# A change to a kernel

A Trainium2 kernel in Tile. Each change is traced through the code before it is run; then its result is given, and at the end why.

## The inputs

From the reference program:

~~~python
kernel_name = 'mk_adj_ffn_d1_adj_256_b60fc5'
~~~

The reference program's inputs, by name, type and shape:

~~~text
x: float32 [4096, 256]
adj: float32 [4096, 4096]
L0_gnn_neigh_W: float32 [256, 256]
L0_gnn_lin_W: float32 [256, 512]
L0_ffn_ln1_w: float32 [256]
L0_ffn_ln2_w: float32 [256]
L0_ffn_wq: float32 [256, 256]
L0_ffn_wk: float32 [128, 256]
L0_ffn_wv: float32 [128, 256]
L0_ffn_wo: float32 [256, 256]
L0_ffn_router_w: float32 [8, 256]
L0_ffn_w1: float32 [8, 682, 256]
L0_ffn_w2: float32 [8, 256, 682]
L0_ffn_w3: float32 [8, 682, 256]
~~~

## The kernel

This version passes the check below. Parts that the changes do not touch are left out, as marked.

~~~python
from contextlib import ExitStack
from itertools import cycle
import concourse.bass as bass
import concourse.tile as tile
from concourse import mybir
from concourse.masks import make_identity, make_causal_mask
from concourse._compat import with_exitstack
F32 = mybir.dt.float32
I32 = mybir.dt.int32
SP = mybir.EngineType.SP
AF = mybir.ActivationFunctionType
ALU = mybir.AluOpType
AX = mybir.AxisListType
PSUM = bass.MemoryType.PSUM
P = 128
N = 4096
C = 256
NB = 8
TB = 4
NH, NKV, HD = 4, 2, 64
HEAD_ORDER = (0, 2, 1, 3)
NE = 8
HID = 682
NF = 5
TAIL = HID - NF * P
T0 = 64
ORDER = (3, 0, 4, 1, 5, 2, 6, 7)
W13 = 2 * NF * P + P
Q = HD // 2
EPS_LN = 1e-5
EPS_RMS = 1e-6
LIMIT = 60.0
GR = 256
SM = 128
NA = -((NE * (GR - 1) - 2 * (N - 512)) // GR)
NW = -((NE * (GR - 1) - 2 * N) // GR)
NG = NW + (2 * N - NW * GR + NE * (SM - 1)) // SM
ALONE = 9
LAST = 3
RARE = 4
NM = NG - RARE
TURNS = list(range(ALONE)) + [
    g for _, g in sorted(
        ((g - first + 0.5) / (end - first), g)
        for first, end in ((ALONE, NW - LAST), (NW, NM)) for g in range(first, end)
    )
# ... lines 47 to 52 stand in the diff
    tc: tile.TileContext,
    x: bass.AP,
    adj: bass.AP,
    neigh_w: bass.AP,
    lin_t: bass.AP,
    wqkv: bass.AP,
    wo_t: bass.AP,
    router_t: bass.AP,
    ln1: bass.AP,
    ln2: bass.AP,
    w13: bass.AP,
    w2: bass.AP,
    cos: bass.AP,
    sin: bass.AP,
    out: bass.AP,
    left_over: bass.AP,
    rare_table: bass.AP,
    rare_mine: bass.AP,
):
    nc = tc.nc
    ctx.enter_context(tc.manual_schedule())
    const = ctx.enter_context(tc.tile_pool(name="const", bufs=1))
    ident = const.tile([P, P], F32, name="ident")
    make_identity(nc, ident)
    tri = const.tile([P, P], F32, name="tri")
    nc.gpsimd.memset(tri, 1.0)
    nc.gpsimd.affine_select(
        out=tri, in_=tri, pattern=[[1, P]], compare_op=ALU.is_gt, fill=0.0,
        base=0, channel_multiplier=-1,
    )
    ones = const.tile([P, P], F32, name="ones")
    nc.gpsimd.memset(ones, 1.0)
    run = [const.tile([P, NE], F32, name=f"run{b}") for b in range(NB + 1)]
    for e in range(NE):
        nc.gpsimd.memset(run[0][:, e : e + 1], float(e * REG))
# ... lines 88 to 99 left out
    cos_l = const.tile([P, TB, HD // 2], F32, name="cos_l")
    sin_l = const.tile([P, TB, HD // 2], F32, name="sin_l")
# ... lines 102 to 109 left out
    qT = [
# ... lines 111 to 125 left out
    def power(dst, src, scale, eps):
        nc.gpsimd.tensor_scalar(dst, src, scale, eps, op0=ALU.mult, op1=ALU.add)
        nc.gpsimd.tensor_tensor(dst, dst, half[:, 0 : dst.shape[1]], op=ALU.pow)
    BOTH = (1.0 + EPS_RMS, EPS_LN * EPS_RMS)
    def normed(dst, b, t, scale):
        nc.vector.tensor_scalar(
            dst, res[b][:, t, :], mv[b][:, t, 0:1], scale, op0=ALU.subtract, op1=ALU.mult
        )
    kv_scope = ExitStack()
    kvp = kv_scope.enter_context(tc.tile_pool(name="kv", bufs=1))
    kT = [kvp.tile([P, 512], F32, name=f"kT{b}") for b in range(NB)]
    vv = [kvp.tile([P, TB, NKV * HD], F32, name=f"vv{b}") for b in range(NB)]
    neighbours = [
        kT[NB - 1].rearrange("p (r i) -> p r i", r=2),
        vv[NB - 1].rearrange("p (r t) c -> p r (t c)", r=2),
# ... lines 141 to 147 left out
        for t, ps in enumerate(banks):
            for c in range(2):
                nc.tensor.matmul(
                    ps[:, 0 : C + 1], neighbours[c][:, r, t * P : (t + 1) * P], m_sb[:, c, :],
                    start=(c == 0), stop=(c == 1),
                )
        deg = pool.tile([P, 2], F32, tag="deg", name=f"deg_{b}_{r}")
        for t, ps in enumerate(banks):
            nc.vector.tensor_scalar_add(deg[:, t : t + 1], ps[:, C : C + 1], 1.0)
        nc.vector.reciprocal(deg, deg)
        for t, ps in enumerate(banks):
            x1 = res[b][:, 2 * r + t, :]
            nc.vector.scalar_tensor_tensor(
                x1, ps[:, 0:C], deg[:, t : t + 1], x1, op0=ALU.mult, op1=ALU.add
            )
    def ratio(pool, b):
        r = pool.tile([P, TB, 1], F32, tag="ratio", name=f"ratio_{b}", bufs=1)
        nc.vector.reciprocal(r, both[b])
        nc.vector.tensor_mul(r, r, rstd[b])
        return r
    def rotated(pool, b, t, hT, pj, ro, r2, cs, sn, unscale):
        for c in range(2):
            nc.tensor.matmul(
                pj[:, 0 : QK + NE], hT[:, c, t * P : (t + 1) * P], wqkv_sb[:, c, 0 : QK + NE],
                start=(c == 0), stop=(c == 1),
            )
        nc.scalar.activation(
            first_lg[b][:, t, :], pj[:, QK : QK + NE], AF.Copy, scale=unscale[:, t]
        )
        qk = pj[:, 0:QK].rearrange("p (h s d) -> p h s d", s=2, d=HD // 2)
        nc.vector.tensor_mul(
            ro.rearrange("p h s d -> p (h s) d"), qk.rearrange("p h s d -> p (h s) d"),
            cs.to_broadcast([P, 12, HD // 2]),
        )
        for s in range(2):
            nc.vector.tensor_mul(
                r2[:, :, s, :], qk[:, :, 1 - s, :], sn.to_broadcast([P, 6, HD // 2])
# ... lines 185 to 190 stand in the diff
        for c in range(2):
            nc.tensor.matmul(
                trf[:, 3, :], hT[:, c, t * P : (t + 1) * P], wqkv_sb[:, c, QK + NE :],
                start=(c == 0), stop=(c == 1),
            )
        for m in range(3):
# ... lines 197 to 203 stand in the diff
        tc.tile_pool(name="gs", bufs=1) as gs,
        tc.tile_pool(name="gx", bufs=2) as gx,
        tc.tile_pool(name="g_tr", bufs=2, space=PSUM) as p_tr,
        tc.tile_pool(name="g_pj", bufs=2, space=PSUM) as p_pj,
        tc.tile_pool(name="g_acc0", bufs=2, space=PSUM) as p_acc0,
        tc.tile_pool(name="g_acc1", bufs=2, space=PSUM) as p_acc1,
    ):
        blocks = {}
        def load_x(b):
            nc.sync.dma_start(res[b], x_blocks[b])
        def load(n):
            if n < NB * NB:
                blocks[n] = adjs.tile([P, TB, 512], F32, tag="a", name=f"a_{n // NB}_{n % NB}")
                nc.sync.dma_start(blocks[n], adj[n // NB, n % NB])
        for h in range(2):
            some = slice(h * TB // 2, (h + 1) * TB // 2)
            nc.sync.dma_start(res[0][:, some], x_blocks[0][:, some])
        wn_sb, l2_sb = qT[4][:, :, 0:C], qT[5][:, :, 0:C]
        nc.scalar.dma_start(wn_sb, neigh_w.rearrange("(c p) o -> p c o", p=P))
        nc.scalar.dma_start(l2_sb, lin_t[C : 2 * C, :].rearrange("(c p) o -> p c o", p=P))
        m_sb = gw.tile([P, 2, C + 1], F32, name="m_sb")
        l1_sb = qT[6][:, :, 0:C]
        nc.scalar.dma_start(l1_sb, lin_t[0:C, :].rearrange("(c p) o -> p c o", p=P))
        wn_less = kT[0].rearrange("p (c o) -> p c o", c=2)
        for n in range(2):
            load_x(1 + n)
            load(n)
        for b in range(3, 6):
            load_x(b)
        tables = {}
        def load_tables(b):
            if b < NB - 1:
                tables[b] = gx.tile([P, 2, 512], F32, tag="tables", name=f"tables_{b}", bufs=1)
            for k, (table, last_sb) in enumerate(((cos, cos_l), (sin, sin_l))):
# ... lines 238 to 252 left out
        def load_rest():
# ... lines 254 to 259 left out
            for j in range(2):
                nc.sync.dma_start(wo_sb[j * HD : (j + 1) * HD, :, 0:C], wo_h[j])
# ... lines 262 to 264 left out
        def scale_rest():
            for c in range(2):
                for at, end, ln in (
                    (0, QK, ln1_sb), (QK, QK + NE, ln2_sb), (QK + NE, 512 + NE, ln1_sb)
                ):
                    w = wqkv_sb[:, c, at:end]
                    nc.scalar.activation(w, w, AF.Copy, scale=ln[:, c : c + 1])
        def bounds():
            ps = p_pj.tile([P, 512], F32, tag="pj", name="p_bounds")
            gram = ps[:, 0 : 3 * HD].rearrange("p (m i) -> p m i", m=3)
            for m in range(3):
                for c in range(2):
                    for j in range(2):
                        head = wqkv_sb[:, c, m * P + j * HD : m * P + (j + 1) * HD]
                        nc.tensor.matmul(
                            gram[j * HD : (j + 1) * HD, m, :], head, head,
                            start=(c == 0), stop=(c == 1), skip_group_check=True,
                        )
            squares = gx.tile([P, HD], F32, tag="rot", name="squares", bufs=1)
# ... lines 284 to 287 left out
        def turn_wo():
            transposed_wo = qT[5][:, :, 0:C]
# ... lines 290 to 295 left out
            nc.scalar.copy(transposed_wo, tr.rearrange("p c j i -> p c (j i)"))
        def router_wo():
            transposed_wo = qT[5][:, :, 0:C]
            ps = p_pj.tile([P, 512], F32, tag="pj", name="p_wo")
# ... lines 300 to 305 left out
            nc.scalar.copy(
                wo_sb[:, :, C:], ps[:, 0 : 2 * NE].rearrange("p (j e) -> p j e", j=2)
            )
        def negate_weights():
            for k in range(2):
                nc.scalar.activation(
                    wn_less[:, k, :], wn_sb[:, k, :], AF.Identity,
                    bias=wn_sb[:, k, C - 1 : C], scale=-1.0,
# ... lines 314 to 316 left out
        def fold(c):
            pm = p_pj.tile([P, 512], F32, tag="pj", name=f"pm_{c}")
# ... lines 319 to 323 left out
            nc.scalar.activation(m_sb[:, c, 0:C], pm[:, :C], AF.Copy, scale=-1.0)
# ... lines 325 to 334 left out
        def transposed(src, dst):
            for h in range(2):
# ... lines 337 to 340 left out
                cols = slice(h * 2 * P, (h + 1) * 2 * P)
                nc.scalar.copy(dst[:, :, cols], tr.rearrange("p c t i -> p c (t i)"))
        turned = {}
        def scales_x(b, at_a_time=TB):
            for t in range(0, TB, at_a_time):
                some = slice(t, t + at_a_time)
                stats(gx, b, range(TB)[some])
                power(rstd[b][:, some], mv[b][:, some, 1:2], 1.0, EPS_LN)
# ... lines 349 to 354 left out
        def turned_x(b):
            turned[b] = qT[b % 4]
            transposed(lambda t, c: g[b][:, t // 2 * 2 + c, t % 2, :], turned[b])
        def halve_x(b):
            nc.scalar.copy(
# ... lines 360 to 368 left out
        sums_at = [
            (
                *(qT[NB - 1][:, c].rearrange("p (k i) -> p k i", k=2) for c in range(2)),
# ... lines 372 to 390 left out
        def features(b):
# ... lines 392 to 394 left out
            for h in range(2):
                pj = p_pj.tile([P, 2, C], F32, tag="pj", name=f"pf_{b}_{h}")
                for t in range(2):
                    for c in range(2):
                        at = (2 * h + t) * P
                        nc.tensor.matmul(
                            pj[:, t, :], fT[:, c, at : at + P], l1_sb[:, c, :],
# ... lines 402 to 404 left out
                nc.vector.tensor_add(x1, x1, pj)
        def aggregate(b, steps):
# ... lines 407 to 413 left out
            for jb in range(NB):
# ... lines 415 to 421 left out
                ):
# ... lines 423 to 430 left out
                    if i == 3:
                        if jb == NB - 1:
                            nc.scalar.copy(u2, p[1])
# ... lines 434 to 447 left out
        def turn_banks(b, r):
            return (
                p_pj.tile([P, 512], F32, tag="pj", name=f"ph_{b}_{r}"),
# ... lines 451 to 456 left out
        def qkv(b):
            made = {}
# ... lines 459 to 463 left out
            def norm():
                made["h0"] = [
                    t.rearrange("p (t c) -> p t c", t=2)
                    for t in (kT[b], vv[b].rearrange("p t c -> p (t c)"))
                ]
                for t in range(TB):
                    nc.vector.tensor_scalar(
                        in_order(made["h0"][t // 2][:, t % 2, :]), in_groups(res[b][:, t, :]),
                        mv[b][:, t, 0:1], both[b][:, t], op0=ALU.subtract, op1=ALU.mult,
                    )
                made["ratio"] = ratio(gx, b)
            def leave():
                for n, h0 in enumerate(made.pop("h0")):
                    nc.sync.dma_start(
                        turning[b % 2][n * 2 * P : (n + 1) * 2 * P].rearrange(
                            "(t p) c -> p t c", p=P
                        ),
                        h0,
                    )
            def fetch():
                made["z"] = qT_all[:, (b + 1) * 1024 : (b + 2) * 1024] if b + 2 < NB else last_z
                squares = turning[b % 2].rearrange("(m i) (g e) -> g i m e", i=Q, g=4)
                for n in range(4):
                    nc.sync.dma_start(
                        made["z"][n * Q : (n + 1) * Q].rearrange("p (m e) -> p m e", e=2 * Q),
                        squares[n],
                    )
            def turn():
                made["hT"] = qT[b]
                z = made.pop("z").rearrange("p (m c d) -> p c m d", c=2, d=Q)
                for c in range(2):
                    nc.vector.transpose(
                        qT[b][:, c, :].rearrange("p (m i) -> p m i", i=Q), z[:, c]
                    )
            def values_and_logits():
                for h in range(2):
                    pj = p_tr.tile([P, 2, 2, P], F32, tag="tr", name=f"pv_{b}_{h}")
                    pj = pj.rearrange("p c t i -> p c (t i)")
                    for i in range(2):
                        at = (2 * h + i) * P
                        for c in range(2):
                            nc.tensor.matmul(
# ... lines 506 to 512 stand in the diff
                            first_lg[b][:, t, :], pj[:, i, 0:NE], AF.Copy,
                            scale=made["ratio"][:, t],
                        )
            def turned_heads(ms):
                pjs = [p_pj.tile([P, 512], F32, tag="pj", name=f"pq_{b}_{m}") for m in ms]
                for m, pj in zip(ms, pjs):
                    for c in range(2):
                        nc.tensor.matmul(
                            pj, wqkv_sb[:, c, m * P : (m + 1) * P], made["hT"][:, c, :],
                            start=(c == 0), stop=(c == 1),
                        )
                for m, pj in zip(ms, pjs):
                    to = kT[b] if m == 2 else qT[b][:, m, :]
                    rot = gx.tile([P, 512], F32, tag="rot", name=f"rot_{b}_{m}", bufs=1)
                    nc.vector.tensor_mul(to, pj, tables[b][:, 0, :])
                    for n in range(4):
                        nc.scalar.activation(
                            rot[n * Q : (n + 1) * Q, :], pj[(n ^ 1) * Q : ((n ^ 1) + 1) * Q, :],
                            AF.Copy, scale=1.0 if n % 2 else -1.0,
                        )
                    nc.gpsimd.tensor_mul(rot, rot, tables[b][:, 1, :])
                    nc.gpsimd.tensor_add(to, to, rot)
            return [
                [scales, lambda: turn_tables(b)], [norm, leave], [],
                [values_and_logits, lambda: turned_heads((2,))], [lambda: turned_heads((0, 1))],
            ], {
                (2, "end"): [fetch], (2, "loaded"): [lambda: spread_tables(b)],
                (3, "end"): [turn],
            }
        scales_x(0, TB // 2)
        for t in range(TB):
            normed_x(0, t)
        idle = p_pj.tile([P, TB, P], F32, tag="pj", name="idle")
        negate_weights()
# ... lines 547 to 587 left out
        nc.scalar.copy(m_late, m_sb)
        load_tables(NB - 1)
    with (
        tc.tile_pool(name="sp", bufs=1) as sp,
        tc.tile_pool(name="eg", bufs=1) as eg,
        tc.tile_pool(name="ex", bufs=2) as ex,
        tc.tile_pool(name="ax", bufs=2) as ax,
        tc.tile_pool(name="a_y", bufs=1, space=PSUM) as p_y,
        tc.tile_pool(name="a_ms", bufs=1, space=PSUM) as p_ms,
    ):
        sc_scope, ctx_h = ExitStack(), ExitStack()
        p_sc0, p_sc1, p_sc2 = (
            sc_scope.enter_context(tc.tile_pool(name=f"a_sc{n}", bufs=bufs, space=PSUM))
# ... lines 601 to 611 left out
        def lend(b, region, after_slots):
            at = b * 1024
            room = {"res": res_all, "qT": qT_all, "late": late}[region][:, at : at + 1024]
            lent.append((slot_now[0] + after_slots, (region, b), room))
        def room_for_probs():
            for known in [k for k in lent if k[0] <= slot_now[0]]:
                lent.remove(known)
                if known[1] not in given_back:
                    ring.insert(0, known[2])
                    homes[id(known[2])] = known[1]
            room = ring.pop(0)
            ring.append(room)
            assert room_of.get(id(room)) not in probs
            return room
        homes, room_of = {}, {}
        lend(3, "late", 0)
        def give_back(keys):
            given_back.update(keys)
            ring[:] = [r for r in ring if homes.get(id(r)) not in given_back]
        p_sc = cycle((p_sc0, p_sc2, p_sc1))
        p_sa = cycle((p_sc0, p_sc2))
        y_banks = [
            pool.tile([P, 512], F32, tag=tag, name=name) for pool, tag, name in (
                (p_sc1, "sc", "y_first"), (p_sc1, "sc", "y_second"), (p_y, "y", "y_third"),
            )
        ]
        y_next = [0]
        def next_bank():
            y_next[0] += 1
            return y_banks[(y_next[0] - 1) % 3]
        def two_banks(name):
            return (
                p_ms.tile([P, 512], F32, tag="ms", name=name), y_banks[y_next[0] % 3],
            )
        latest = []
        def order_of(b):
            whole, (d0, *part) = range(TB * b), range(TB * b, TB * b + TB)
            if not b:
                return [d0, *part]
# ... lines 651 to 657 stand in the diff
        sum_rooms = [
            room.rearrange("p (j i) -> p j i", j=2)
            for room in (
                *(late[:, k * 1024 : (k + 1) * 1024] for k in (5, 4)),
                *(sum_all[:, k * 1024 : (k + 1) * 1024] for k in (0, 1)),
# ... lines 663 to 690 stand in the diff
            off = max(s - TB * b, 0) * P
            pt = probs[b, p, s]
            first, second = order_of(b)[0:2]
            if s == first:
                sums[b, p] = sum_rooms[(2 * ORDER.index(b) + p) % 4]
                if b == 0:
                    nc.vector.tensor_copy(sums[b, p], pt)
                return
            before = probs[b, p, first] if s == second and b else sums[b, p]
            nc.vector.tensor_add(
                sums[b, p][:, :, off:], before[:, :, off:], pt[:, :, : 512 - off]
            )
        def values(b, p, s):
            sb, i = divmod(s, TB)
            off = i * P if sb == b else 0
# ... lines 706 to 719 stand in the diff
            nc.scalar.copy(ys[b, p], first)
            nc.vector.tensor_add(ys[b, p], ys[b, p], second)
        def normalize_pair(b, p):
            den = p_ms.tile([P, 512], F32, tag="ms", name=f"dn_{b}_{p}")
            total = sums.pop((b, p))
            for j in range(2):
                nc.tensor.matmul(
                    den[j * HD : (j + 1) * HD, :], ones[:, 0:HD], total[:, j, :],
                    start=True, stop=True,
                )
            rden = ax.tile([P, 512], F32, tag="rden", name=f"rden_{b}_{p}")
            nc.scalar.copy(rden, den)
            nc.vector.reciprocal(rden, rden)
            nc.vector.tensor_mul(ys[b, p], ys[b, p], rden)
        def denominators(b):
            den = p_ms.tile([P, 512], F32, tag="ms", name=f"dn_{b}")
            for p in range(2):
                total = sums.pop((b, p))
                for j in range(2):
                    h = 2 * p + j
                    nc.tensor.matmul(
                        den[32 * h : 32 * (h + 1), :], ones[:, 0:32], total[:, j, :],
                        start=True, stop=True, skip_group_check=True, tile_position=(0, 32 * h),
                    )
            dens = ax.tile([P, 512], F32, tag="rden", name=f"dens_{b}")
            nc.scalar.copy(dens, den)
            narrow = ax.tile([P, 16], F32, tag="narrow", name=f"narrow_{b}")
            for h in range(NH):
                nc.sync.dma_start(
                    narrow[32 * h : 32 * (h + 1), :],
                    dens[32 * h : 32 * h + 1, :].rearrange("o (k i) -> o k i", i=16),
                )
            narrows[b] = narrow
        def inverted(b):
            narrow = narrows.pop(b)
            nc.vector.reciprocal(narrow, narrow)
            at = ORDER.index(b) % 2
# ... lines 757 to 759 left out
            for p in range(2):
                for j in range(2):
                    h = 2 * p + j
                    nc.sync.dma_start(
                        qT[b][j * HD : (j + 1) * HD, p, :],
                        inverses[at, h : h + 1, :].to_broadcast([HD, 512]),
                    )
        def normalize(b):
            for p in range(2):
                nc.vector.tensor_mul(ys[b, p], ys[b, p], qT[b][:, p, :])
# ... lines 770 to 794 left out
        def residual(b):
# ... lines 796 to 801 left out
            if b == ORDER[-1]:
                free(put, "first sums", "the tokens of the first groups are others")
                join(put, "last x")
        def squared(b, h):
            if h == 0:
                squares[b] = ax.tile([P, TB, 1], F32, tag="ss", name=f"ss_{b}")
            for t in range(2 * h, 2 * h + 2):
                nc.scalar.activation(
                    qT[b][:, 0, 0:C], flats[b][:, t, 0:C], AF.Square, accum_out=squares[b][:, t]
                )
            if h == 1:
                power(squares[b], squares[b], 1.0 / C, EPS_RMS)
                lend(b, "qT", 4)
# ... lines 815 to 825 left out
        def choose(b):
            pr = picks[b][1]
            nc.scalar.activation(pr, pr, AF.Exp)
# ... lines 829 to 858 left out
        def place(b):
            row = flats[b]
            oh1, oh2, m1, m2, den, took = chosen.pop(b)
            k = ORDER.index(b)
# ... lines 863 to 870 left out
            else:
                pls = two_banks(f"pl_{b}")
                for r in range(2):
                    some = slice(r * HP, (r + 1) * HP)
                    for i, w in ((0, tri), (1, ones)):
                        for h in range(2):
                            to = slice(h * HP, (h + 1) * HP)
                            nc.tensor.matmul(
                                pls[r][to, i * n : (i + 1) * n], w[some, to], flat[0][some],
# ... lines 880 to 904 left out
        def scaled(b, t):
# ... lines 906 to 908 left out
            nc.gpsimd.iota(
                row[:, t, C : C + 1].bitcast(I32), pattern=[[0, 1]],
                base=b * 512 + t * P, channel_multiplier=1,
# ... lines 912 to 917 left out
        def scatter(b, t, k):
# ... lines 919 to 929 left out
            if b == ORDER[-1]:
                free(put, "first reads", "the rows of the first groups are others")
# ... lines 932 to 983 left out
        def last_qkv():
            b, made = NB - 1, {}
            turning_l = tc.dram_tile([512, C], F32, name="turning_l")
            z = late[:, LATE_Z : LATE_Z + 1024]
            def norm():
# ... lines 989 to 994 left out
                made["ratio"] = ratio(ax, b)
# ... lines 996 to 1004 left out
            def turn():
                made["hT"] = qT[b]
                parts = z.rearrange("p (m c d) -> p c m d", c=2, d=Q)
                for c in range(2):
                    nc.vector.transpose(
                        qT[b][:, c, :].rearrange("p (m i) -> p m i", i=Q), parts[:, c]
                    )
            def rotate(t, pj):
                room = hTs[t % 2]
                ro, r2 = (
                    room.rearrange("p k i -> p (k i)")[:, k : k + 384].rearrange(
                        "p (h s d) -> p h s d", s=2, d=HD // 2
# ... lines 1017 to 1019 left out
                rotated(
                    ax, b, t, made["hT"], pj, ro, r2,
                    cos_l[:, t, None, :], sin_l[:, t, None, :], made["ratio"],
                )
                made[t] = ro
            def turn_heads(t, bank):
                tr = bank.rearrange("p (c t i) -> p c t i", c=2, t=2)
                heads(ax, b, t, made["hT"], made.pop(t), tr)
# ... lines 1028 to 1050 left out
        def guard():
            six = {}
            def first():
# ... lines 1054 to 1079 left out
            return [first], [None], [second]
        pad = eg.tile([P, ROW], F32, name="pad")
        nc.gpsimd.memset(pad, 0.0)
        nc.gpsimd.iota(
            pad[:, C : C + 1].bitcast(I32), pattern=[[0, 1]], base=N, channel_multiplier=1
        )
        nc.sync.dma_start(lists[NE * REG :, :], pad)
        def step_iota(name, n, first, step):
            t = eg.tile([P, n], F32, name=name)
            nc.gpsimd.iota(
                t, pattern=[[step, n]], base=first, channel_multiplier=0,
# ... lines 1091 to 1096 left out
        base = eg.tile([P, NE + 1], F32, name="base")
        nc.gpsimd.iota(
            base, pattern=[[REG, NE + 1]], base=0, channel_multiplier=0,
# ... lines 1100 to 1104 left out
        def make_table(b, whole, g0, n):
# ... lines 1106 to 1109 left out
            nc.vector.tensor_sub(left, run[b], base[:, 0:NE])
# ... lines 1111 to 1130 left out
            nc.vector.tensor_sub(skip, base[:, 1 : NE + 1], base[:, 0:NE])
# ... lines 1132 to 1136 left out
            skips = eg.tile([P, n, NE], F32, tag="skips", name="skips" + k)
            nc.vector.tensor_mul(skips, past, skip[:, None, :].to_broadcast([P, n, NE]))
            first = eg.tile([P, n, 1], F32, tag="first", name="first" + k)
            nc.vector.tensor_reduce(first, skips, AX.X, ALU.add)
            ff = first.rearrange("p g o -> p (g o)")
            nc.vector.scalar_tensor_tensor(
                ff, ff, base[:, 0:1], starts[size][:, 0:n], op0=ALU.add, op1=ALU.add
# ... lines 1144 to 1155 left out
            if whole:
# ... lines 1157 to 1159 left out
                nc.vector.scalar_tensor_tensor(
                    base[:, 0:NE], left, float(size), base[:, 0:NE], op0=ALU.mult, op1=ALU.add
# ... lines 1162 to 1176 left out
        def write_pads():
            for e in range(NE):
# ... lines 1179 to 1181 left out
                free(put, "first reads", "the rows of the first groups come before the list's end")
# ... lines 1183 to 1213 left out
        def loaded(i, get):
            if i < NA:
                free(get, "late writes", "the rows of the first groups are whole by then")
                join(get, "first reads")
# ... lines 1218 to 1258 left out
        def begin_inputs():
# ... lines 1260 to 1264 left out
            for h in range(n):
                nc.scalar.copy(in_groups(tokens[:, h]), in_order(listed[:, h]))
# ... lines 1267 to 1273 left out
            for c in range(2):
                nc.scalar.activation(
                    xT[:, c, :], tr[:, c].rearrange("p h i -> p (h i)"), AF.Copy,
                    scale=ln2_sb[:, c : c + 1],
# ... lines 1278 to 1287 left out
        def scale_inputs(k):
            xT = room_for_inputs(k)
            for c in range(2):
                nc.scalar.activation(
                    xT[:, c, :].rearrange("p (m i) -> p m i", i=Q), turned_of[k][:, c],
                    AF.Copy, scale=ln2_sb[:, c : c + 1],
# ... lines 1294 to 1318 left out
        def sums13(k):
# ... lines 1320 to 1326 left out
            for n, name in enumerate(("S1", "S2", "S4")):
                m[name] = rooms13[SPLIT13.index(k) % 2][:, n]
# ... lines 1329 to 1334 left out
        def sums_x(k, turned):
            xT = inputs_of[TURNS[k]]
            room = kT[6 + SPLIT13.index(k) % 2].rearrange("p (n i) -> p n i", n=4)
# ... lines 1338 to 1352 left out
        def hidden_seven(k, step, behind, pending=None):
# ... lines 1354 to 1356 left out
            room_x = (
                qT_all[:, 2 * (2 * W13) + W2 :] if SPLIT13.index(k) % 2
# ... lines 1359 to 1366 left out
            for n, (k0, k1) in enumerate(((0, NF - 1), (NF - 1, NF))):
                q = Part()
                q.chunks = range(k0, k1)
                q.rows = slice(k0, k1)
# ... lines 1371 to 1385 left out
            def product(q, bank, left, right, first=False):
                for n, c in enumerate(q.chunks):
                    nc.tensor.matmul(
                        bank[:, n, :], m[left][:, c, :], m[right],
                        start=first and n == 0, stop=True, skip_group_check=True,
                    )
            def copied(dst, q, bank):
                nc.scalar.copy(dst, bank[:, 0 : len(q.chunks), :])
# ... lines 1394 to 1462 left out
        def split(k, hT):
# ... lines 1464 to 1468 left out
            for n, s in enumerate(("S1", "S2", "S4")):
                m[s] = kT[SEVEN.index(k) % 2 * 3 + n][:, 0 : 3 * P].rearrange("p (j i) -> p j i", j=3)
# ... lines 1471 to 1477 left out
        def sums2(k):
# ... lines 1479 to 1485 left out
            for n, s in enumerate(("T1", "T2", "T4")):
                m[s] = vv[SEVEN.index(k) % 2 * 3 + n][:, 0:3, :]
# ... lines 1488 to 1493 left out
        def seven_products(k):
# ... lines 1495 to 1513 left out
            c = [vv[6 + k % 2].rearrange("p (r h) o -> p r h o", r=2)[:, r] for r in range(2)]
            u2 = u4 = c[0][:, 1]
            u3 = c[1][:, 1]
            nc.scalar.copy(u2, p[1])
# ... lines 1518 to 1525 left out
        def hidden(k, step=None, behind=None):
# ... lines 1527 to 1530 left out
            early = behind in turned_of
            if early:
                scale_inputs(behind)
            for q in range(0, NF + 1, 2):
# ... lines 1535 to 1561 left out
                if q == 0 and behind is not None:
                    for j in turns_in.pop(k, []):
                        turn(j)
                    if not early:
# ... lines 1566 to 1577 left out
        def combine(k):
# ... lines 1579 to 1598 left out
            def products(h):
                cols = slice(h * P, (h + 1) * P)
                for q in range(NF + 1):
                    nc.tensor.matmul(
                        ps[h if last else 0][:, h, :],
                        hT[:, q, cols], w2_sb[:, q, :], start=(q == 0), stop=(q == NF),
# ... lines 1605 to 1611 left out
            for h in range(n):
                if last:
                    products(h)
                if seven or n == 1:
                    nc.scalar.activation(
                        y[:, h, :],
                        done[h].rearrange("p h o -> p (h o)") if seven else ps[0][:, h, :],
                        AF.Copy, scale=gt[:, h],
# ... lines 1620 to 1635 left out
                if i < NA:
                    free(put, "last x", "the tokens of the first groups are others")
                    join(put, "first sums")
# ... lines 1639 to 1653 left out
        keys = [(b, p, s) for b in ORDER for p in range(2) for s in order_of(b)]
        PLACES = len(keys) // 2
        later = {}
        taken = {n // 2 for n, (b, p, s) in enumerate(keys) if s == order_of(b)[-1]}
# ... lines 1658 to 1675 left out
        for n, (b, p, s) in enumerate(keys[:-1]):
            if s == order_of(b)[-1]:
# ... lines 1678 to 1688 left out
        later.setdefault(end - 12, []).append(
            lambda: give_back([("qT", b) for b in range(NB)]
# ... lines 1691 to 1699 left out
        for n, (b, p, s) in enumerate(keys):
            for m in range(scored, min(n + LEAD + (s == order_of(b)[0]) + 1, len(keys))):
# ... lines 1702 to 1712 left out
            if s == order_of(b)[-1]:
# ... lines 1714 to 1789 left out
):
    nc = tc.nc
    const = ctx.enter_context(tc.tile_pool(name="y_const", bufs=1))
    sb = ctx.enter_context(tc.tile_pool(name="y_sb", bufs=2))
# ... lines 1794 to 1797 left out
    columns = const.tile([P, P], F32, name="y_columns")
    tiles = const.tile([P, N // P], F32, name="y_tiles")
    for t, n in ((columns, 1), (tiles, P)):
        nc.gpsimd.iota(
            t, pattern=[[n, t.shape[-1]]], base=0, channel_multiplier=0,
# ... lines 1803 to 1812 left out
    for i in range(RARE):
        at = entry(table[0:1, 0, i : i + 1], NE * REG)
        r = sb.tile([P, ROW], F32, tag="r", name=f"y_rows_{i}")
        nc.sync.dma_start(r, lists[bass.ds(at, P), :])
        e = entry(table[0:1, 1, i : i + 1], NE - 1)
        w13_sb = sb.tile([P, 2, W13], F32, tag="w13", name=f"y_w13_{i}")
        nc.sync.dma_start(w13_sb, w13[bass.ds(e, 1)].rearrange("o p c w -> p (o c) w"))
        w2_sb = sb.tile([P, NF + 1, C], F32, tag="w2", name=f"y_w2_{i}")
        nc.sync.dma_start(w2_sb, w2[bass.ds(e, 1)].rearrange("o p k c -> p (o k) c"))
        x2 = sb.tile([P, 2, 4, Q], F32, tag="x2", name=f"y_x2_{i}")
        nc.vector.tensor_copy(x2, r[:, 0:C].rearrange("p (g c d) -> p c g d", g=4, c=2))
        tr = p_y.tile([P, 2, P], F32, tag="y", name=f"y_tr_{i}")
        xT = sb.tile([P, 2, P], F32, tag="xT", name=f"y_xT_{i}")
        for c in range(2):
            nc.tensor.transpose(tr[:, c, :], x2[:, c].rearrange("p g d -> p (g d)"), ident)
            nc.scalar.activation(
                xT[:, c, :], tr[:, c, :], AF.Copy, scale=ln2_sb[:, c : c + 1]
            )
        hT = sb.tile([P, NF + 1, P], F32, tag="hT", name=f"y_hT_{i}")
# ... lines 1832 to 1839 left out
        for q in range(NF):
            h1, h3 = product(2 * q), product(2 * q + 1)
            si = sb.tile([P, P], F32, tag="si", name=f"y_si_{i}_{q}")
# ... lines 1843 to 1845 left out
        si = sb.tile([P, P], F32, tag="si", name=f"y_si_{i}_t")
# ... lines 1847 to 1850 left out
        ps = p_y.tile([P, C], F32, tag="y", name=f"y_ye_{i}")
        for q in range(NF + 1):
            rows = slice(0, P) if q < NF else slice(T0, T0 + TAIL)
# ... lines 1854 to 1856 left out
        pick = sb.tile([P, NE], F32, tag="pick", name=f"y_pick_{i}")
        nc.vector.tensor_mul(pick, r[:, C + 1 : ROW], mine[:, i, :])
        gt = sb.tile([P, 1], F32, tag="gt", name=f"y_gt_{i}")
        nc.vector.tensor_reduce(gt, pick, AX.X, ALU.add)
        y = const.tile([P, C], F32, name=f"y_y_{i}")
        nc.vector.tensor_scalar(y, ps, gt, None, op0=ALU.mult)
        ys.append(y)
        number = sb.tile([P, 1], F32, tag="number", name=f"y_number_{i}")
# ... lines 1865 to 1868 left out
    for t in range(N // P):
        ps = p_y.tile([P, C], F32, tag="y", name=f"y_add_{t}")
        for i in range(RARE):
            mask = sb.tile([P, P], F32, tag="mask", name=f"y_mask_{t}_{i}")
            nc.vector.tensor_scalar(
                mask, columns, numbers[i][:, t : t + 1], None, op0=ALU.is_equal
            )
            nc.tensor.matmul(ps, mask, ys[i], start=(i == 0), stop=(i == RARE - 1))
        o = sb.tile([P, C], F32, tag="o", name=f"y_o_{t}")
# ... lines 1878 to 1898 left out
):
    nc = tc.nc
    const = ctx.enter_context(tc.tile_pool(name="z_const", bufs=1))
# ... lines 1902 to 1917 left out
    qT = [const.tile([P, 2, 512], F32, name=f"z_qT{b}") for b in range(NB)]
# ... lines 1919 to 1935 left out
    def rms_scale(pool, src, b):
# ... lines 1937 to 1941 left out
        nc.scalar.activation(rr, ss, AF.Sqrt, bias=eps_rms, scale=1.0 / C)
# ... lines 1943 to 1946 left out
    kvp = kv_scope.enter_context(tc.tile_pool(name="z_kv", bufs=1))
    kT = [kvp.tile([P, 512], F32, name=f"z_kT{b}") for b in range(NB)]
    vv = [kvp.tile([P, TB, NKV * HD], F32, name=f"z_vv{b}") for b in range(NB)]
    with (
        tc.tile_pool(name="z_gw", bufs=1) as gw,
        tc.tile_pool(name="z_adjs", bufs=4) as adjs,
        tc.tile_pool(name="z_gx", bufs=2) as gx,
        tc.tile_pool(name="z_g_acc", bufs=4, space=PSUM) as p_acc,
        tc.tile_pool(name="z_g_tr", bufs=2, space=PSUM) as p_tr,
        tc.tile_pool(name="z_g_pj", bufs=2, space=PSUM) as p_pj,
    ):
# ... lines 1958 to 1971 left out
        cos_sb = gw.tile([P, NB * TB, HD // 2], F32, name="z_cos_sb")
        nc.scalar.dma_start(cos_sb, cos.rearrange("(t p) d -> p t d", p=P))
        sin_sb = gw.tile([P, NB * TB, HD // 2], F32, name="z_sin_sb")
# ... lines 1975 to 1979 left out
        for c in range(2):
            pm = p_pj.tile([P, 512], F32, tag="pj", name=f"z_pm_{c}")
# ... lines 1982 to 1988 left out
        def transposed(src, dst, scale):
            for h in range(2):
# ... lines 1991 to 1996 left out
                cols = slice(h * 2 * P, (h + 1) * 2 * P)
                if scale is None:
                    nc.scalar.copy(dst[:, :, cols], tr.rearrange("p c t i -> p c (t i)"))
                else:
                    for c in range(2):
                        nc.scalar.activation(
                            dst[:, c, cols], tr[:, c].rearrange("p t i -> p (t i)"),
                            AF.Copy, scale=scale[:, c : c + 1],
                        )
        def features(b):
# ... lines 2007 to 2013 left out
            for t in range(TB):
                pj = p_pj.tile([P, 512], F32, tag="pj", name=f"z_pf_{b}_{t}")
                for c in range(2):
                    nc.tensor.matmul(
                        pj, fT[:, c, t * P : (t + 1) * P], ml_sb[:, c, :],
                        start=(c == 0), stop=(c == 1),
                    )
                nc.scalar.copy(g[b][:, t, 0:C], pj[:, 0:C])
                nc.vector.tensor_add(res[b][:, t, :], res[b][:, t, :], pj[:, C : 2 * C])
# ... lines 2023 to 2042 left out
        def qkv(b):
# ... lines 2044 to 2054 left out
            for t in range(TB):
                pj = p_pj.tile([P, 512], F32, tag="pj", name=f"z_pq_{b}_{t}")
                for c in range(2):
                    nc.tensor.matmul(
                        pj, hT[:, c, t * P : (t + 1) * P], wqkv_sb[:, c, :],
                        start=(c == 0), stop=(c == 1),
                    )
                nc.scalar.copy(vv[b][:, t, :], pj[:, 384:512])
                qk = pj[:, 0:384].rearrange("p (h s d) -> p h s d", s=2, d=HD // 2)
                cs = cos_sb[:, b * TB + t, None, :]
                sn = sin_sb[:, b * TB + t, None, :]
                ro = gx.tile([P, 6, 2, HD // 2], F32, tag="ro", name=f"z_ro_{b}_{t}")
                r2 = gx.tile([P, 6, 2, HD // 2], F32, tag="r2", name=f"z_r2_{b}_{t}")
                nc.vector.tensor_mul(
                    ro.rearrange("p h s d -> p (h s) d"),
                    qk.rearrange("p h s d -> p (h s) d"),
                    cs.to_broadcast([P, 12, HD // 2]),
                )
                for s in range(2):
                    nc.vector.tensor_mul(
                        r2[:, :, s, :], qk[:, :, 1 - s, :], sn.to_broadcast([P, 6, HD // 2])
# ... lines 2076 to 2080 left out
                trf = tr.rearrange("p a b i -> p (a b) i")
                for m in range(3):
                    nc.tensor.transpose(trf[:, m, :], rof[:, m * P : (m + 1) * P], ident)
                nc.scalar.copy(qT[b][:, :, t * P : (t + 1) * P], trf[:, 0:2, :])
                nc.vector.tensor_copy(kT[b][:, t * P : (t + 1) * P], trf[:, 2, :])
# ... lines 2086 to 2092 left out
    with (
        tc.tile_pool(name="z_sp", bufs=4) as sp,
        tc.tile_pool(name="z_ax", bufs=2) as ax,
        tc.tile_pool(name="z_a_sc", bufs=3, space=PSUM) as p_sc,
        tc.tile_pool(name="z_a_tr", bufs=2, space=PSUM) as p_tr,
        tc.tile_pool(name="z_a_av", bufs=2, space=PSUM) as p_av,
        tc.tile_pool(name="z_a_ms", bufs=1, space=PSUM) as p_ms,
    ):
        probs, dens, avs, ys, flats = {}, {}, {}, {}, {}
        n_copies = [0]
        def scores(t, p):
# ... lines 2104 to 2109 left out
            for sb in range(b + 1):
                w = 512 if sb < b else (tt + 1) * P
                pss = []
                for j in range(2):
                    ps = p_sc.tile([P, 512], F32, tag="sc", name=f"z_sc_{t}_{p}_{j}_{sb}")
                    hd = slice(j * HD, (j + 1) * HD)
                    nc.tensor.matmul(
                        ps[:, :w], qT[b][hd, p, tt * P : (tt + 1) * P], kT[sb][hd, :w],
# ... lines 2118 to 2120 left out
                whole = w if sb < b else w - P
                for j in range(2):
                    if whole:
                        nc.vector.tensor_scalar(
                            s_sb[j][:, sb * 512 : sb * 512 + whole], pss[j][:, :whole],
                            HD ** -0.5, None, op0=ALU.mult, op1=ALU.max,
                            accum_out=mx[j][:, n : n + 1],
                        )
                    if sb == b:
                        diag = s_sb[j][:, t * P : (t + 1) * P]
                        nc.vector.scalar_tensor_tensor(
                            diag, pss[j][:, whole:w], HD ** -0.5, mask,
# ... lines 2133 to 2137 left out
            for j in range(2):
# ... lines 2139 to 2141 left out
                nc.scalar.activation(
                    s_sb[j][:, : (t + 1) * P], s_sb[j][:, : (t + 1) * P], AF.Exp,
# ... lines 2144 to 2146 left out
        def values(t, p):
            b, tt = divmod(t, TB)
            if p == 0:
                avs[t] = p_av.tile([P, NH, HD], F32, tag="av", name=f"z_av_{t}")
            s_sb = probs.pop((t, p))
            units = [(j, sb) for j in range(2) for sb in range(b + 1)]
            pts = {}
            def transposes(u):
                j, sb = u
                k = TB if sb < b else tt + 1
                tr = p_tr.tile([P, TB, P], F32, tag="tr", name=f"z_trp_{t}_{p}_{j}_{sb}")
                for i in range(k):
                    s = sb * TB + i
                    nc.tensor.transpose(tr[:, i, :], s_sb[j][:, s * P : (s + 1) * P], ident)
                pt = ax.tile([P, TB, P], F32, tag="pt", name=f"z_pt_{t}_{p}_{j}_{sb}", bufs=3)
                if n_copies[0] % 5 < 3:
                    nc.scalar.copy(pt[:, :k, :], tr[:, :k, :])
                else:
                    nc.vector.tensor_copy(pt[:, :k, :], tr[:, :k, :])
                n_copies[0] += 1
                pts[u] = pt
            def products(u):
                j, sb = u
                pt = pts.pop(u)
                for i in range(TB if sb < b else tt + 1):
                    s = sb * TB + i
                    nc.tensor.matmul(
                        avs[t][:, p + 2 * j, :], pt[:, i, :],
                        vv[sb][:, i, j * HD : (j + 1) * HD],
# ... lines 2176 to 2182 left out
            if p == 1:
                if tt == 0:
                    ys[b] = ax.tile([P, TB, NH, HD], F32, tag="y", name=f"z_y_{b}", bufs=1)
                rden = ax.tile([P, NH, 1], F32, tag="rden", name=f"z_rden_{t}")
                nc.vector.reciprocal(rden, dens.pop(t)[:, :, None])
                nc.vector.tensor_mul(
                    ys[b][:, tt], avs.pop(t), rden.to_broadcast([P, NH, HD])
                )
        def project(b):
# ... lines 2192 to 2195 left out
            for h in range(2):
# ... lines 2197 to 2202 left out
                yT = ax.tile([P, 2, 2, P], F32, tag="pt", name=f"z_yT_{b}_{h}", bufs=3)
                nc.scalar.copy(yT, tr)
# ... lines 2205 to 2221 left out
        def route(b):
            x2 = flats.pop(b)
            flatT = qT[b]
            for h in range(2):
# ... lines 2226 to 2231 left out
                for c in range(2):
                    nc.scalar.activation(
                        flatT[:, c, h * 2 * P : (h + 1) * 2 * P],
                        tr[:, c].rearrange("p t i -> p (t i)"),
                        AF.Copy, scale=ln2_sb[:, c : c + 1],
# ... lines 2237 to 2252 left out
            nc.scalar.activation(pr, pr, AF.Exp)
# ... lines 2254 to 2292 left out
        for n in sorted(later):
# ... lines 2294 to 2296 left out
    with (
        tc.tile_pool(name="z_ew", bufs=2) as ew,
        tc.tile_pool(name="z_ex", bufs=2) as ex,
        tc.tile_pool(name="z_e_h", bufs=6, space=PSUM) as p_h,
        tc.tile_pool(name="z_e_y", bufs=2, space=PSUM) as p_y,
    ):
# ... lines 2303 to 2309 left out
        def hidden(e, b):
            w13_sb = weights[e][0]
            hT = ex.tile([P, NF + 1, 512], F32, tag="hT", name=f"z_hT_{e}_{b}")
            def product(m):
                ps = p_h.tile([P, 512], F32, tag="h", name=f"z_h_{e}_{b}_{m}")
                for c in range(2):
                    nc.tensor.matmul(
                        ps, w13_sb[:, c, m * P : (m + 1) * P], qT[b][:, c, :],
# ... lines 2318 to 2333 left out
        def combine(e, b, hT):
            w2_sb = weights[e][1]
            for h in range(2):
                ps = p_y.tile([P, 2, C], F32, tag="y", name=f"z_ye_{e}_{b}_{h}")
                for t in range(2):
                    cols = slice((2 * h + t) * P, (2 * h + t + 1) * P)
                    for k in range(NF + 1):
                        rows = slice(0, P) if k < NF else slice(T0, T0 + TAIL)
                        nc.tensor.matmul(
                            ps[:, t, :], hT[rows, k, cols], w2_sb[rows, k, :],
# ... lines 2344 to 2354 left out
        before = None
# ... lines 2356 to 2379 left out
def _rope_tables():
    import numpy as np
    inv_freq = 1.0 / 10000.0 ** (np.arange(0, HD, 2, dtype=np.float32) / HD)
    freqs = np.outer(np.arange(N, dtype=np.float32), inv_freq)
    return np.cos(freqs).astype(np.float32), np.sin(freqs).astype(np.float32)
def _layout(i):
# ... lines 2386 to 2388 left out
    wq = i["L0_ffn_wq"].reshape(NH, HD, C)[list(HEAD_ORDER)].reshape(NH * HD, C)
# ... lines 2390 to 2440 left out
~~~

## The check

Each version is built for the chip and then run in the instruction-level simulator with its race detector on. The run must end, and the outputs must be finite and agree with the reference within bounds. A version can fail by a data race, a semaphore race, a deadlock, NaN or inf, wrong values, a read of memory that it has not written, or a refusal by the build. The simulator fills memory that was never written with NaN and refuses most reads of bytes that still belong to an earlier tile. Tile gives a tile its slot at its first write; tiles of one tag take their slots in the order in which the code first writes them, while other ready work may be reordered; a deadlock over slots is found when the kernel is built.

## Change 1, to the kernel above

~~~diff
--- before.py
+++ after.py
@@ -47,6 +47,9 @@
 ] + list(range(NW - LAST, NW)) + list(range(NM, NG))
 REG = N + SM
 ROW = C + 1 + NE
+HP = P // 2
+def key_half(t, k):
+    return slice((k ^ t % 2) * HP, ((k ^ t % 2) + 1) * HP)
 @with_exitstack
 def fast_kernel(
     ctx: ExitStack,
@@ -185,6 +188,12 @@
             )
         nc.gpsimd.tensor_sub(ro[:, :, 0, :], ro[:, :, 0, :], r2[:, :, 0, :])
         nc.gpsimd.tensor_add(ro[:, :, 1, :], ro[:, :, 1, :], r2[:, :, 1, :])
+    def value_rows(b, t, made):
+        if t % 2 == 0:
+            nc.scalar.copy(vv[b][:, t, :], made)
+        else:
+            for k in range(2):
+                nc.scalar.copy(vv[b][k * HP : (k + 1) * HP, t, :], made[key_half(t, k)])
     def heads(pool, b, t, hT, ro, tr):
         rof = ro.rearrange("p h s d -> p (h s d)")
         trf = tr.rearrange("p a b i -> p (a b) i")
@@ -197,7 +206,7 @@
             nc.tensor.transpose(trf[:, m, :], rof[:, m * P : (m + 1) * P], ident)
         nc.scalar.copy(qT[b][:, :, t * P : (t + 1) * P], trf[:, 0:2, :])
         nc.scalar.copy(kT[b][:, t * P : (t + 1) * P], trf[:, 2, :])
-        nc.scalar.copy(vv[b][:, t, :], trf[:, 3, :])
+        value_rows(b, t, trf[:, 3, :])
     with (
         tc.tile_pool(name="gw", bufs=1) as gw,
         tc.tile_pool(name="adjs", bufs=3) as adjs,
@@ -506,7 +515,8 @@
                                 pj[:, i, 0 : NE + P], made["hT"][:, c, at : at + P],
                                 wqkv_sb[:, c, QK:], start=(c == 0), stop=(c == 1),
                             )
-                    nc.scalar.copy(vv[b][:, 2 * h : 2 * h + 2, :], pj[:, :, NE : NE + P])
+                    for i in range(2):
+                        value_rows(b, 2 * h + i, pj[:, i, NE : NE + P])
                     for i in range(2):
                         t = 2 * h + i
                         nc.scalar.activation(
@@ -651,7 +661,6 @@
             return [
                 *whole[:-2], part[0], whole[-2], part[1], whole[-1], part[2], d0,
             ]
-        HP = P // 2
         probs, sums, accs, ys, flats, chosen, squares, picks, narrows = ({} for _ in range(9))
         puts = []
         sum_all = ax.tile([P, 2 * 1024], F32, name="sum_all", bufs=1)
@@ -663,28 +672,51 @@
             )
         ]
         inverses = tc.dram_tile([2, NH, 512], F32, name="inverses")
+        passed = {(r, c): 0 for r in range(2) for c in range(2)}
+        def in_turn(columns):
+            order = sorted(passed, key=lambda q: (passed[q], q[1], q[0]))
+            for q in order:
+                passed[q] += columns(*q)
+            return order
+        def narrowed(b, s):
+            if s // TB != b:
+                return 0, 0
+            late_half = 1 - s % 2
+            return tuple(HP if k == late_half else 0 for k in range(2))
         def scores(b, p, s):
             sb, i = divmod(s, TB)
             off = i * P if sb == b else 0
             w = 512 - off
             ps = next(p_sa).tile([P, 2, 512], F32, tag="sc", name=f"sc_{b}_{p}_{s}")
-            for k in range(2):
-                for j in range(2):
-                    hd = slice(j * HD, (j + 1) * HD)
-                    nc.tensor.matmul(
-                        ps[k * HP : (k + 1) * HP, j, :w],
-                        kT[sb][hd, i * P + k * HP : i * P + (k + 1) * HP], qT[b][hd, p, off:],
-                        start=True, stop=True,
-                    )
+            skips = narrowed(b, s)
+            for j, k in in_turn(lambda j, k: w - skips[k]):
+                hd = slice(j * HD, (j + 1) * HD)
+                nc.tensor.matmul(
+                    ps[k * HP : (k + 1) * HP, j, skips[k] : w],
+                    kT[sb][hd, i * P :][:, key_half(i, k)], qT[b][hd, p, off + skips[k] :],
+                    start=True, stop=True,
+                )
             room = room_for_probs()
             room_of[id(room)] = b, p, s
             pt = room.rearrange("p (j i) -> p j i", j=2)
-            nc.scalar.activation(pt[:, :, :w], ps[:, :, :w], AF.Exp, scale=HD ** -0.5)
+            begin = max(skips)
+            nc.scalar.activation(
+                pt[:, :, begin:w], ps[:, :, begin:w], AF.Exp, scale=HD ** -0.5
+            )
             if sb == b:
-                nc.gpsimd.affine_select(
-                    out=pt[:, :, 0:P], in_=pt[:, :, 0:P], pattern=[[0, 2], [1, P]],
-                    compare_op=ALU.is_ge, fill=0.0, base=0, channel_multiplier=-1,
-                )
+                early = skips.index(0)
+                for k in (early, 1 - early):
+                    some, cols = slice(k * HP, (k + 1) * HP), slice(skips[k], skips[k] + HP)
+                    if k == early:
+                        nc.scalar.activation(
+                            pt[some, :, cols], ps[some, :, cols], AF.Exp, scale=HD ** -0.5
+                        )
+                    else:
+                        nc.gpsimd.memset(pt[some, :, 0:HP], 0.0)
+                    nc.gpsimd.affine_select(
+                        out=pt[some, :, cols], in_=pt[some, :, cols], pattern=[[0, 2], [1, HP]],
+                        compare_op=ALU.is_ge, fill=0.0, base=0, channel_multiplier=-1,
+                    )
             probs[b, p, s] = pt
             latest[:] = [pt]
         def totals(b, p, s):
@@ -706,14 +738,14 @@
             pt = probs.pop((b, p, s))
             if s == order_of(b)[0]:
                 accs[b, p] = next_bank(), next_bank()
-            for k in range(2):
-                some = slice(k * HP, (k + 1) * HP)
-                for j in range(2):
-                    hd = slice(j * HD, (j + 1) * HD)
-                    nc.tensor.matmul(
-                        accs[b, p][k][hd, off:], vv[sb][some, i, hd], pt[some, j, : 512 - off],
-                        start=(s == order_of(b)[0]), stop=(s == order_of(b)[-1]),
-                    )
+            skips = narrowed(b, s) if s != order_of(b)[0] else (0, 0)
+            for k, j in in_turn(lambda k, j: 512 - off - skips[k]):
+                some, hd = slice(k * HP, (k + 1) * HP), slice(j * HD, (j + 1) * HD)
+                nc.tensor.matmul(
+                    accs[b, p][k][hd, off + skips[k] :], vv[sb][some, i, hd],
+                    pt[some, j, skips[k] : 512 - off],
+                    start=(s == order_of(b)[0]), stop=(s == order_of(b)[-1]),
+                )
         def unload(b, p):
             ys[b, p] = ax.tile([P, 512], F32, tag=f"yT{p}", name=f"yT_{b}_{p}")
             first, second = accs.pop((b, p))
~~~

### Trace

1. Hunks in order.
 - Module level: `HP = 64` and `key_half(t, k)` are added.
 - `value_rows` is added. It makes one ACT copy for even t and two 64-partition copies for odd t, into `vv[b]`.
 - `heads` calls it on `trf[:, 3, :]`.
 - `values_and_logits` calls it once per i on `pj[:, i, NE : NE + P]` (tag "tr").
 - The local `HP` goes.
 - `passed`, `in_turn` and `narrowed` are added. `scores` reorders and narrows its matmuls into `ps` (tag "sc", two banks), splits the exp, and replaces one `affine_select` by a memset and two selects on `pt`.
 - `values` reorders and narrows its matmuls into the `accs` banks.
 - No pool, tag, buffer size or hand-written semaphore changes.

2. Names. Does anything that used the local `HP` lose it? `place` reads `slice(r * HP, (r + 1) * HP)`; that now resolves to the module constant, of equal value 64. `key_half` is also at module level. `value_rows` sits after `vv = [...]` and before `heads`, and both of its callers are closures of the same function. All names are bound before they are called.

3. Key permutation. For t = 0, `key_half(0,0)` = 0:64 and `key_half(0,1)` = 64:128. For t = 1, k=0 gives `(0 ^ 1)*64` = 64:128, and k=1 gives 0:64. `k ^ t % 2` parses as `k ^ (t % 2)`, since % binds tighter. So in odd tiles partition half 0 holds the late keys. In `scores`, `kT[sb][hd, i * P :][:, key_half(i, k)]` places them that way in `ps`. In `values`, `vv[sb][some, i, hd]` reads rows that `value_rows` filled from `made[key_half(t, k)]`. TB = 4, so the parity of s equals that of i, and probabilities and values pair up in off-diagonal blocks as well. Block 7 is produced by `turn_heads` through `heads`, which goes through `value_rows`; blocks 0 to 6 go through `values_and_logits`. `kT` itself keeps natural column order.

4. Is the shifted ACT copy legal? For t = 1 it reads PSUM partitions 64:128 and writes SBUF 0:64, and the reverse. Starts are multiples of 32 with 64 partitions. The file already shifts between quadrants on ACT in `rot[n * Q : (n + 1) * Q, :], pj[(n ^ 1) * Q : ...]`. Shapes are [64,128] against [64,128], fp32. ACT may read PSUM.

5. `vv[b]` was the room for `h0`, which `leave` sends by DMA. Could the narrower copies overwrite it early? Each is an ordinary tile access, so Tile records the overlap with the DMA's read of the same tile and adds the wait. `values` reading rows 0:64 of an odd tile depends on the k=0 copy, and rows 64:128 on the k=1 copy. Both copies are recorded.

6. `in_turn`. `passed` has the four keys (0,0), (1,0), (0,1), (1,1). First call, b=0, s=0: all are 0, sorted by (0, c, r), so the order is exactly that list. `narrowed(0,0)` gives late_half = 1 and skips (0, 64), so with w = 512 the k=0 entries gain 512 and the k=1 entries 448. The next call starts with the k=1 pairs. `order` is a finished list before the increments, so each pair is issued exactly once per call.

7. Matmul shapes in `scores`. i=0: k=0 writes columns 0:512 and k=1 writes 64:512, moving width `qT[b][hd, p, 64:]` = 448. i=1 (off 128, w 384): skips (64, 0), k=0 writes 64:384 from qT columns 192:512, width 320. i=3 (off 384, w 128): skips (64, 0), k=0 writes 64:128 from 448:512, width 64. Widths match everywhere, and a column c of `ps` is still query off + c.

8. Banks. The Trainium skill's PSUM page warns that different row tiles must not write one bank together, and that a first matmul clears the written bits of its bank in the quadrants it covers. In `scores`, j selects both the row tile and the bank, while k selects quadrants 0-1 or 2-3. In `values`, k selects both row tile and bank, and j the quadrants. Any order of the four keeps one row tile per bank and one group per bank and quadrant pair, so no start flag clears a neighbour's sums.

9. Unwritten PSUM. On the diagonal the late half's columns 0:64 of `ps` are never written. Are they read? The first exp reads `begin:w` with begin = 64, written in both halves. The second reads only `ps[some, :, 0:64]` for `early = skips.index(0)`: half 0 for even s, half 1 for odd s, and there skip is 0 so all of it was written. Off the diagonal, skips are (0, 0) and begin is 0. No read touches the gap.

10. Coverage of `pt` on a diagonal tile. Early half 0:64: second exp, then select. Early half 64:128: first exp, no mask needed since queries 64 and up follow keys 0 to 63. Late half 0:64: memset to zero. Late half 64:128: first exp, then select. Thus `totals`, which reads `pt[:, :, : 512 - off]`, finds every byte written and the masked ones zero. The memset's order after old readers of the room is tracked by Tile like any write.

11. Select mask. `pattern=[[0, 2], [1, HP]]`, base 0, multiplier -1: column x is kept where x − p ≥ 0. For the early half at columns 0:64, local key p and query x agree. For the late half at columns 64:128 both are offset by 64, so the same formula serves. Does p count from the operand's first partition? One of the two selects always starts at partition 64. If p were absolute, that one would zero its block. The Trainium skill does not say, and the printed selects with full partitions do not distinguish. An operand is a start plus a count of active channels, which fits a local count; this stays the main open risk. In all other respects the operands are legal: SBUF, GpSimd, starts 0 or 64.

12. `values`. b=0: the first tile is s=0, a diagonal one, but skips are forced to (0, 0), so all 512 columns of both banks get start=True, with zeros from the memset. Then s=1 accumulates k=0 at 192:512 and k=1 at 128:512; s=3 ends with k=0 at 448:512. b=1: order 0,1,4,2,5,3,6,... start at s=0 with width 512.

13. Correction to step 12's list: for b=1, `whole[:-2]` = 0,1, `part[0]` = 5, then 2, 6, 3, 7 and `d0` = 4. The start at s=0 covers both banks. The last, s=4, has off 0 and skips (0, 64), so k=1 stops on 64:512. The skipped part would add only zeros. The stop on a part of the columns already occurs for b=0 at s=3 (384:512 before the change), and per the PSUM page the last flag has no effect on the data.

14. Waits. The PE waits on ACT and GpSimd results of `pt` through Tile; the `ps` slot is released after both exps. Neither waits on work issued later in the same body, so no cycle forms.

15. Weighing: indices, masks, start coverage and dependencies close. The riskiest new access is the unwritten corner of `ps`, closed by `begin = max(skips)` with the early half's own exp and the memset. What remains is the partition origin of the select, where wrong values would follow if it were absolute. The forecast is a pass.

Verdict before the run: it passes the check (chance of passing: 83 in 100).

### Result

The version passed the check.

## Why change 1 passed

A near version read memory that it had not written, or went out of bounds:

~~~text
RuntimeError: Attempt to read data for psum tensor sc_3_0_13_3025 (id: 149) accessed memory that's potentially conflicting with
  - sc_3_0_8_2999 (line 690, id: 147)
~~~

From that version to this one:

~~~diff
--- before.py
+++ after.py
@@ -700,13 +700,21 @@
             room_of[id(room)] = b, p, s
             pt = room.rearrange("p (j i) -> p j i", j=2)
-            nc.scalar.activation(pt[:, :, :w], ps[:, :, :w], AF.Exp, scale=HD ** -0.5)
+            begin = max(skips)
+            nc.scalar.activation(
+                pt[:, :, begin:w], ps[:, :, begin:w], AF.Exp, scale=HD ** -0.5
+            )
             if sb == b:
-                for some, first in (
-                    [(slice(0, P), 0)] if i % 2 == 0
-                    else [(slice(k * HP, (k + 1) * HP), (1 - k) * HP) for k in range(2)]
-                ):
+                early = skips.index(0)
+                for k in (early, 1 - early):
+                    some, cols = slice(k * HP, (k + 1) * HP), slice(skips[k], skips[k] + HP)
+                    if k == early:
+                        nc.scalar.activation(
+                            pt[some, :, cols], ps[some, :, cols], AF.Exp, scale=HD ** -0.5
+                        )
+                    else:
+                        nc.gpsimd.memset(pt[some, :, 0:HP], 0.0)
                     nc.gpsimd.affine_select(
-                        out=pt[some, :, 0:P], in_=pt[some, :, 0:P], pattern=[[0, 2], [1, P]],
-                        compare_op=ALU.is_ge, fill=0.0, base=-first, channel_multiplier=-1,
+                        out=pt[some, :, cols], in_=pt[some, :, cols], pattern=[[0, 2], [1, HP]],
+                        compare_op=ALU.is_ge, fill=0.0, base=0, channel_multiplier=-1,
                     )
             probs[b, p, s] = pt
~~~

It could most easily have broken at the corner of `ps` that the narrowed matmuls no longer write. On a diagonal tile they write `ps[k * HP : (k + 1) * HP, j, skips[k] : w]`, so the late half leaves columns 0:64 untouched.

The near version read that corner with `pt[:, :, :w], ps[:, :, :w]`. Its message names `sc_3_0_13`: b=3, s=13, i=1, so `w` is 384 and skips are (64, 0). Partitions 0:64, columns 0:64 were unwritten and still held `sc_3_0_8`. The order for b=3 runs 8, 9, 13 and `p_sa` alternates two pools, so 8 and 13 share one. Block 3 leads `ORDER`, which makes 13 the first diagonal tile.

Here `begin = max(skips)` starts the common exp at 64, which both halves wrote. The early half's columns 0:64 get their own exp, and `memset(pt[some, :, 0:HP], 0.0)` fills the late half without reading PSUM.

The deciding rule comes from the check and the message: most reads of bytes that still belong to an earlier tile are refused, the exp's read of `ps` among them. The near version's select would have overwritten the stale corner with zero, so on a chip its fault was likely harmless (not run).

The trace in hindsight. Step 9 decided it: it found the unwritten corner and closed it with `begin` and the `early` exp, and step 10 found `pt` fully written.

Step 12 is false on one point: "order 0,1,4,2,5,3,6,..." should be 0, 1, 5, 2, 6, 3, 7, 4 for b=1; step 13 gives this.

Step 6 takes the wrong first call. `ORDER` begins with 3 and `keys` follows it, so the first call is b=3, s=0, where skips are (0, 0), all four keys gain 512 and the second call keeps the same order. That each pair is issued exactly once per call still holds.

Step 11 left open whether p counts from the operand's first partition. It does for Pool, and the pass agrees: an absolute count would have zeroed the select block at partition 64.

To carry over. When matmuls into a PSUM tile are narrowed for some partitions, check that each later read of that tile skips the columns left unwritten there, even where a mask would discard the values afterwards.
